# A change to a kernel

A Trainium2 kernel in raw Bass. Each change is traced through the code before it is run; then its result is given, and at the end why.

## The inputs

From the reference program:

~~~python
kernel_name = 'mk_seq_preln_d1_jaxref_r4_9e2440'
~~~

The reference program's inputs, by name, type and shape:

~~~text
L0_attn_x: float32 [2, 1024, 512]
L0_attn_wq: float32 [512, 512]
L0_attn_wk: float32 [512, 128]
L0_attn_wv: float32 [512, 128]
L0_attn_wo: float32 [512, 512]
L0_ffn_gate_W_packed: int32 [4096, 256]
L0_ffn_gate_scales: float32 [4096, 16]
L0_ffn_up_W_packed: int32 [4096, 256]
L0_ffn_up_scales: float32 [4096, 16]
L0_ffn_down_W_packed: int32 [512, 2048]
L0_ffn_down_scales: float32 [512, 128]
~~~

## The kernel

This version passes the check below. Parts that the changes do not touch are left out, as marked.

~~~python
from contextlib import ExitStack
import concourse.bass as bass
import numpy as np
from concourse import mybir
F32 = mybir.dt.float32
F32R = mybir.dt.float32r
BF16 = mybir.dt.bfloat16
FP8 = mybir.dt.float8e5
I32 = mybir.dt.int32
U32 = mybir.dt.uint32
ALU = mybir.AluOpType
ACT = mybir.ActivationFunctionType
AX_X = mybir.AxisListType.X
P = 128
B, T, D = 2, 1024, 512
HEADS, KV_HEADS, HD = 16, 4, 32
REP = HEADS // KV_HEADS
KV = KV_HEADS * HD
MLP, QBLOCK = 4096, 32
TILES = B * T // P
QT_TILES = T // P
DC = D // P
BANK = 512
EPS = 1e-5
MASKED = -1e30
VW = 2 * HD + 1
GELU_C, GELU_A = 0.7978845608028654, 0.044715
GROUP = 2 * P
GROUPS = MLP // GROUP
CHUNKS = B * T // BANK
WORDS = D // 2 * GROUP // P
CODE_SCALE = float(2 ** 14)
class Slots:
    def __init__(self, count, period, first, lag, lead=0):
        self.count, self.period, self.first, self.lag, self.lead = count, period, first, lag, lead
    def run(self, eng, emit):
        loops = (self.count - self.first) // self.period
        for j in range(-self.lead, self.first):
            emit(0, j)
        with eng.Fori(0, loops) as k:
            for j in range(self.first, self.first + self.period):
                emit(k, j)
        for j in range(self.first, self.count + self.lag - loops * self.period):
            emit(loops, j)
    def live(self, k, j):
        return not isinstance(k, int) or 0 <= self.period * k + j < self.count
def wait(eng, sem, value):
    if not isinstance(value, int) or value > 0:
        eng.wait_ge(sem, value)
def block_kernel(nc, x_in, wq_in, wk_in, wv_in, wo_in, rope_in, codes_in, scales_in, out):
    with ExitStack() as ctx:
        def sem(name):
            return ctx.enter_context(nc.semaphore(name))
        def in_scope(scope):
            return lambda name, cols, dt=F32: scope.enter_context(nc.sbuf_tensor(name, [P, cols], dt))
# ... lines 56 to 61 stand in the diff
        stats = sb("stats", 2 * 6)
        mean_var = sb("mean_var", 4 * 2)
        var_eps = sb("var_eps", 4)
        rstd = sb("rstd", 4)
        minus_half = sb("minus_half", 1)
        xn = [sb(f"xn{r}", D) for r in range(2)]
        lhs_hi = [sb(f"lhs_hi{r}", D, F32R) for r in range(2)]
        lhs_lo = [sb(f"lhs_lo{r}", D, F32R) for r in range(2)]
        neg_part = [sb(f"neg_part{r}", REP * 2) for r in range(2)]
        neg_max = sb("neg_max", REP)
        max_parts = [sb(f"max_parts{r}", REP * 2, F32R) for r in range(4)]
        inv_sum = [sb(f"inv_sum{r}", REP) for r in range(2)]
        with ExitStack() as scope_c:
            sb = in_scope(scope_c)
            q_nat = sb("q_nat", KV_HEADS * TILES * P)
            wo_hi = sb("wo_hi", DC * D, F32R)
            wo_lo = sb("wo_lo", DC * D, F32R)
# ... lines 79 to 90 stand in the diff
                    qk_raw = [sb(f"qk_raw{r}", D + KV) for r in range(2)]
                    by_cos = [sb(f"by_cos{r}", D + KV) for r in range(2)]
                    by_sin = [sb(f"by_sin{r}", D + KV) for r in range(2)]
# ... lines 94 to 100 stand in the diff
                probs_hi = [sb(f"probs_hi{r}", BANK, F32R) for r in range(4)]
                probs_lo = [sb(f"probs_lo{r}", BANK, F32R) for r in range(4)]
                out_t = [sb(f"out_t{r}", BANK) for r in range(2)]
                part_hi = [sb(f"part_hi{r}", P) for r in range(2)]
                part_lo = [sb(f"part_lo{r}", P) for r in range(2)]
                q_parts = [sb(f"q_parts{r}", REP * 4 * HD, F32R) for r in range(2)]
                q_stack = [sb(f"q_stack{r}", REP * P, F32R) for r in range(QT_TILES)]
            with ExitStack() as scope_d:
                sb = in_scope(scope_d)
                xt_hi = sb("xt_hi", DC * B * T, F32R)
                xt_lo = sb("xt_lo", DC * B * T, F32R)
# ... lines 112 to 119 left out
        sb = in_scope(ctx)
        wg_hi[1] = sb("wg_hi1", 6 * WORDS, F32R)
        wg_lo[1] = sb("wg_lo1", 6 * WORDS, F32R)
        act_hi = [sb(f"act_hi{r}", BANK, F32R) for r in range(4)]
        act_lo = [sb(f"act_lo{r}", BANK, F32R) for r in range(4)]
        y_buf = [sb(f"y_buf{r}", BANK) for r in range(2)]
        psum = ctx.enter_context(nc.psum_tensor("psum", [P, 8 * BANK], F32))
        def bank(n, cols=BANK, at=0):
            return psum[:, n * BANK + at:n * BANK + at + cols]
        x_in_dma = [sem("x_in_dma0"), sem("x_in_dma1")]
        w_dma, rope_dma, wo_dma = sem("w_dma"), sem("rope_dma"), sem("wo_dma")
        consts = sem("consts")
        w_hi_done, w_lo_done = sem("w_hi_done"), sem("w_lo_done")
        wo_hi_done, wo_lo_done = sem("wo_hi_done"), sem("wo_lo_done")
        a_stats, a_mean, a_veps, a_rstd, a_xn = (sem("a_" + n) for n in ("stats", "mean", "veps", "rstd", "xn"))
        a_xt_ps, a_xt_hi, a_xt_lo = sem("a_xt_ps"), sem("a_xt_hi"), sem("a_xt_lo")
        a_qkv_ps, a_qkv_sb, a_rope, a_rotated, a_k_hi, a_k_parts, a_kt_ps, a_kt_sb = (sem("a_" + n) for n in (
            "qkv_ps", "qkv_sb", "rope", "rotated", "k_hi", "k_parts", "kt_ps", "kt_sb"))
        b_q_hi, b_q_parts, b_qt_ps, b_qt_sb = sem("b_q_hi"), sem("b_q_parts"), sem("b_qt_ps"), sem("b_qt_sb")
        b_by_query, b_part_max, b_max, b_max_hi, b_max_parts, b_mt_ps, b_mt_sb = (sem("b_" + n) for n in (
            "by_query", "part_max", "max", "max_hi", "max_parts", "mt_ps", "mt_sb"))
# ... lines 141 to 147 stand in the diff
            c_xt_lo = (sem("c_" + n) for n in ("attn", "at_ps", "at_hi", "at_lo", "proj", "x", "stats", "mean",
                                               "veps", "rstd", "xn", "xt_ps", "xt_hi", "xt_lo"))
        codes_dma, scales_dma = sem("codes_dma"), sem("scales_dma")
        d_bits, d_w, d_w_hi, d_w_lo = sem("d_bits"), sem("d_w"), sem("d_w_hi"), sem("d_w_lo")
        d_gate, d_up, d_square, d_inner, d_tanh, d_gelu, d_y, d_y_hi, d_y_lo, d_down, d_acc = (
            sem("d_" + n) for n in ("gate", "up", "square", "inner", "tanh", "gelu", "y", "y_hi", "y_lo", "down",
                                    "acc"))
        out_dma = sem("out_dma")
        waits_of_pool, waits_of_dve = sem("waits_of_pool"), sem("waits_of_dve")
        passed = {}
        def wait_apart(eng, sem, value):
            wait(eng, sem, value)
            if not isinstance(value, int):
                eng.sem_inc(passed[eng.engine])
        def f32(ap):
# ... lines 163 to 176 stand in the diff
            i = max(i for i in range(QT_TILES) if FIRST_CHUNK[i] <= c)
            pair = k + j // PAIR_CHUNKS
            return pair, i, c - FIRST_CHUNK[i], QT_TILES * pair + i, PAIR_CHUNKS * k + j
        def unit_at(k, j):
            if not BS.live(k, j):
                return None
            pair, i, kb, u, _ = chunk(k, j)
            return (pair, i, u) if kb == 0 else None
        def units_before(k, j):
            if isinstance(k, int):
                j = min(j, PAIR_CHUNKS * (UNITS // QT_TILES - k))
                if PAIR_CHUNKS * k + j <= 0:
                    return 0
            return chunk(k, j - 1)[3] + 1
        def n_parts(i):
            return -(-(i + 1) * P // BANK)
        def pieces_of(i):
            out = []
            for c in range(n_parts(i)):
                keys = min((i + 1) * P - c * BANK, BANK)
                heads = min(REP, BANK // keys)
# ... lines 198 to 203 stand in the diff
            pair, i, kb, u, _ = chunk(k, j)
            p = [(PIECES_BEFORE[-1] * pair + n, n % 2, *rest) for n, rest in enumerate(pieces_of(i), PIECES_BEFORE[i])]
            return (pair, i, u), p[len(p) * kb // (i + 1):len(p) * (kb + 1) // (i + 1)], kb == i
        C = Slots(TILES, period=2, first=6, lag=4)
        GROUP_ITEMS = CHUNKS * 2
        DS = Slots(GROUPS * GROUP_ITEMS, period=2 * GROUP_ITEMS, first=GROUP_ITEMS, lag=2)
        PIECE_AT = {2: 0, 4: 1, 6: 2}
        def piece(k, j):
            if j % GROUP_ITEMS in PIECE_AT and DS.live(k, j + GROUP_ITEMS):
                m = PIECE_AT[j % GROUP_ITEMS]
                g = j // GROUP_ITEMS + 1
                return m, g % 2, 6 * k + 3 * g + m
# ... lines 216 to 222 stand in the diff
        @block.sync
        def _(sp):
            for u in range(TILES // 2):
                wait(sp, x_in_dma[u % 2], 16 * (u // 2))
                sp.dma_start(x_res[:, u * 2 * D:(u + 1) * 2 * D].rearrange("p (n d) -> p n d", n=2),
                             x_in[u * 2 * P:(u + 1) * 2 * P, :].rearrange("(n p) d -> p n d", p=P)
# ... lines 229 to 238 stand in the diff
                sp.dma_start(scales[:], scales_in[bass.ds(g, 1), :, :].rearrange("g s w -> (g s) w").unsqueeze(1)
                             .broadcast_to([P // 16, 16, 3 * WORDS])).then_inc(scales_dma, 16)
            load_group(0)
            with sp.Fori(1, GROUPS) as g:
                sp.wait_ge(d_w, g * 3)
                load_group(g)
            for j in range(CHUNKS):
                sp.wait_ge(d_acc, 4 * ((GROUPS - 1) * CHUNKS + j + 1))
                sp.dma_start(out[j * BANK:(j + 1) * BANK, :].rearrange("(n p) d -> p n d", p=P),
                             x_res[:, j * 4 * D:(j + 1) * 4 * D].rearrange("p (n d) -> p n d", n=4)
                             ).then_inc(out_dma, 16)
            sp.wait_ge(out_dma, 16 * CHUNKS)
        @block.gpsimd
        def _(pool):
            passed[pool.engine] = waits_of_pool
            pool.memset(minus_half[:], -0.5).then_inc(consts, 1)
            pool.memset(ident[:], 0.0).then_inc(consts, 1)
            pool.memset(ident_bf[:], 0.0).then_inc(consts, 1)
            pool.memset(causal[:], 0.0).then_inc(consts, 1)
            pool.memset(causal_t[:], 0.0).then_inc(consts, 1)
            for r in range(2):
                first = by_g(k_parts[r][:], P)[:, :, 0:HD]
                pool.memset(f32(first), 0.0).then_inc(consts, 1)
# ... lines 262 to 275 stand in the diff
                                   ALU.add).then_inc(veps_sem, 1)
                pool.wait_ge(veps_sem, t + 1)
                pool.tensor_tensor(rstd[:, r:r + 1], var_eps[:, r:r + 1], minus_half[:],
                                   ALU.pow).then_inc(rstd_sem, 1)
            def slot_a(k, j):
                t, r = A.period * k + j, j % 4
                if A.live(k, j):
                    inverse_deviation(t, r, a_mean, a_veps, a_rstd)
                if A.live(k, j - 3):
                    t, r = t - 3, (j - 3) % 2
                    wait_apart(pool, a_rope, t + 1)
                    wait_apart(pool, a_k_parts, t - 1)
                    cos, sin = (s[r][:].rearrange("p (h a d) -> p h a d", a=2, d=HD // 2) for s in (by_cos, by_sin))
                    q_out = q_nat[:].rearrange("p (g c) -> p g c", g=KV_HEADS)[:, :, bass.ds(t * P, P)]
                    k_out = k_nat[r][:].rearrange("p (h a d) -> p h a d", a=2, d=HD // 2)
                    for a in range(2):
                        pool.tensor_tensor(
                            q_out.rearrange("p g (h a d) -> p g h a d", a=2, d=HD // 2)[:, :, :, a, :],
                            cos[:, 0:HEADS, a, :].rearrange("p (g h) d -> p g h d", g=KV_HEADS),
                            sin[:, 0:HEADS, 1 - a, :].rearrange("p (g h) d -> p g h d", g=KV_HEADS), ALU.add)
# ... lines 296 to 300 left out
                    slots = k_parts[r][:].rearrange("p (g s d) -> p g s d", g=KV_HEADS, s=4)
                    k_in = k_nat[r][:].rearrange("p (g d) -> p g d", d=HD)
                    twice = k_nat[r][:].rearrange("p (g d) -> p g d", d=HD).unsqueeze(2).broadcast_to(
                        [P, KV_HEADS, 2, HD])
                    pool.tensor_copy(slots[:, :, 1:3, :], twice).then_inc(a_k_hi, 1)
                    pool.wait_ge(a_k_hi, t + 1)
                    pool.tensor_tensor(slots[:, :, 3, :], k_in, f32(slots[:, :, 1, :]),
                                       ALU.subtract).then_inc(a_k_parts, 1)
            A.run(pool, slot_a)
# ... lines 310 to 318 stand in the diff
                q_in = q_nat[:, bass.ds(u * P, P)].rearrange("p (h d) -> p h d", h=REP)
                pool.tensor_copy(slots[:, :, 1::2, :], q_in.unsqueeze(2).broadcast_to([P, REP, 2, HD])
                                 ).then_inc(b_q_hi, 1)
# ... lines 322 to 355 stand in the diff
                                           ALU.add).then_inc(b_out, 1)
            BS.run(pool, slot_b)
            pool.wait_ge(b_out, KV_HEADS * TILES)
            def weights_low(m, buf, n):
                pool.wait_ge(d_w_hi, n + 1)
                pool.tensor_tensor(columns(wg_lo[buf], m), w_full[:], f32(columns(wg_hi[buf], m)),
                                   ALU.subtract).then_inc(d_w_lo, 1)
            for m in range(3):
                weights_low(m, 0, m)
            def slot_c(k, j):
                t = 2 * k + j
                if C.live(k, j):
                    wait_apart(pool, c_at_ps, t - 1)
                    pool.tensor_copy(by_g(attn[j % 2][:], P),
                                     q_nat[:].rearrange("p (g c) -> p g c", g=KV_HEADS)[:, :, bass.ds(t * P, P)]
# ... lines 371 to 374 left out
            def slot_d(k, j):
                s = DS.period * k + j
                if p := piece(k, j):
                    weights_low(*p)
                if DS.live(k, j):
                    pool.wait_ge(d_y_hi, s + 1)
                    pool.tensor_tensor(act_lo[j % 4][:], y_buf[j % 2][:], f32(act_hi[j % 4][:]),
                                       ALU.subtract).then_inc(d_y_lo, 1)
# ... lines 383 to 396 stand in the diff
                    r = (j - 1) % 2
                    act.wait_ge(a_xt_ps, t)
                    wait(act, a_qkv_ps, t - 2)
                    act.activation(lhs_hi[r][:], bank(r), ACT.Copy).then_inc(a_xt_hi, 1)
                if A.live(k, j - 4):
                    act.wait_ge(a_kt_ps, t - 3)
                    act.activation(by_g(k_stack[:], B * T)[:, :, bass.ds((t - 4) * P, P)],
                                   by_g(bank(6 + j % 2), P), ACT.Copy).then_inc(a_kt_sb, 1)
                if A.live(k, j - 2):
# ... lines 406 to 418 stand in the diff
            def maxima_out(pair, i, u):
# ... lines 420 to 425 stand in the diff
                    queries_out(*unit)
                if BS.live(k, j):
                    pair, i, kb, u, n = chunk(k, j)
                    act.wait_ge(b_by_key, n + 1)
                    wait(act, b_pv, n - 3)
                    act.activation(probs[j % 4][:], bank(2 + j % 2), ACT.Exp).then_inc(b_exp, 1)
                    if j % 2 == 0:
                        act.wait_ge(b_exp, n + 1)
                        act.activation(probs_hi[j % 4][:], probs[j % 4][:], ACT.Copy).then_inc(b_hi[0], 1)
                if BS.live(k, j - 4):
                    pair, i, kb, u, n = chunk(k, j - 4)
                    if kb == i:
                        act.wait_ge(b_pv, n + 1)
                        wait(act, b_out_ps, u - 1)
                        act.activation(out_t[i % 2][0:VW, :], bank(4 + 3 * (i % 2))[0:VW, :],
                                       ACT.Copy).then_inc(b_out_sb, 1)
            BS.run(act, slot_b)
            def weights_high(m, buf, n):
                act.wait_ge(d_w, n + 1)
                act.activation(columns(wg_hi[buf], m), w_full[:], ACT.Copy).then_inc(d_w_hi, 1)
            for m in range(3):
                weights_high(m, 0, m)
            def slot_c(k, j):
                t = 2 * k + j
                if C.live(k, j - 1):
                    r = (j - 1) % 2
                    act.wait_ge(c_at_ps, t)
                    wait(act, c_proj, t - 2)
                    act.activation(lhs_hi[r][:], bank(r), ACT.Copy).then_inc(c_at_hi, 1)
                if C.live(k, j - 4):
                    act.wait_ge(c_xt_ps, t - 3)
                    act.activation(xt_hi[:].rearrange("p (c t) -> p c t", c=DC)[:, :, bass.ds((t - 4) * P, P)],
                                   bank(4 + j % 2).rearrange("p (c t) -> p c t", c=DC),
                                   ACT.Copy).then_inc(c_xt_hi, 1)
            C.run(act, slot_c)
            def slot_d(k, j):
                s = DS.period * k + j
                if DS.live(k, j):
                    y = y_buf[j % 2]
                    act.wait_ge(d_gate, s + 1)
                    wait(act, d_y_lo, s - 1)
                    act.activation(y[:], bank(j % 2), ACT.Square).then_inc(d_square, 1)
                    act.wait_ge(d_inner, s + 1)
                    act.activation(y[:], y[:], ACT.Tanh, scale=GELU_C * GELU_A).then_inc(d_tanh, 1)
                if p := piece(k, j):
                    wait(act, d_down, DS.period * k + j // GROUP_ITEMS * GROUP_ITEMS)
                    weights_high(*p)
                if DS.live(k, j):
                    act.wait_ge(d_y, s + 1)
                    wait(act, d_down, s - 3)
                    act.activation(act_hi[j % 4][:], y[:], ACT.Copy).then_inc(d_y_hi, 1)
            DS.run(act, slot_d)
        @block.vector
        def _(dve):
# ... lines 480 to 485 left out
            def normalise(t, r, r4, xn_sem):
                dve.tensor_scalar(xn[r][:], x_tile(t), mean_var[:, 2 * r4:2 * r4 + 1], rstd[:, r4:r4 + 1],
                                  ALU.subtract, ALU.mult).then_inc(xn_sem, 1)
            def slot_a(k, j):
                t = A.period * k + j
                if A.live(k, j):
                    wait_apart(dve, x_in_dma[j // 2 % 2], 16 * (k + j // 4 + 1))
# ... lines 493 to 499 stand in the diff
                    wait(dve, a_xt_ps, t - 2)
                    normalise(t - 1, (j - 1) % 2, (j - 1) % 4, a_xn)
# ... lines 502 to 507 stand in the diff
                            table = rope[:, bass.ds((t - 3) * 4 * HD + (2 * i + which) * HD, HD)]
                            last = dve.tensor_tensor(
                                dst[:, at:at + n * HD].rearrange("p (h d) -> p h d", d=HD),
                                qk_raw[r][:, at:at + n * HD].rearrange("p (h d) -> p h d", d=HD),
                                table.unsqueeze(1).broadcast_to([P, n, HD]), ALU.mult)
                    last.then_inc(a_rope, 1)
                if A.live(k, j - 1):
                    r = (j - 1) % 2
# ... lines 516 to 523 stand in the diff
                    dve.wait_ge(b_by_query, n + 1)
                    dve.tensor_reduce(
                        neg_part[i % 2][:].rearrange("p (h c) -> p h c", h=REP)[:, heads.start:heads.stop, c],
                        bank(r, len(heads) * keys).rearrange("p (h k) -> p h k", h=len(heads)), axis=AX_X,
                        op=ALU.max, negate=True).then_inc(b_part_max, 1)
                if last:
# ... lines 530 to 533 left out
                    wait(dve, b_mt_ps, u - 3)
                    both = max_parts[i % 4][:].rearrange("p (h s) -> p h s", h=REP)
                    dve.tensor_copy(both[:, :, 0], neg_max[:]).then_inc(b_max_hi, 1)
                    dve.wait_ge(b_max_hi, u + 1)
# ... lines 538 to 543 stand in the diff
                if BS.live(k, j - 1) and j % 2 == 0:
                    r = (j - 1) % 4
                    dve.wait_ge(b_exp, PAIR_CHUNKS * k + j)
                    dve.tensor_copy(probs_hi[r][:], probs[r][:]).then_inc(b_hi[1], 1)
# ... lines 548 to 555 stand in the diff
                        dve.wait_ge(b_out_ps, u + 1)
                        dve.reciprocal(inv[:], out3[:, :, VW - 1]).then_inc(b_inv, 1)
                        dve.wait_ge(b_inv, u + 1)
                        wait(dve, b_out, u - 1)
                        inv3 = inv[:].unsqueeze(2).broadcast_to([P, REP, HD])
                        for dst, at in ((part_hi, 0), (part_lo, HD)):
                            last = dve.tensor_tensor(dst[i % 2][:].rearrange("p (h d) -> p h d", h=REP),
                                                     out3[:, :, at:at + HD], inv3, ALU.mult)
                        last.then_inc(b_scaled, 1)
            BS.run(dve, slot_b)
            def unpack(m, n, group_count):
# ... lines 567 to 584 left out
                for nibble in range(2):
                    last = dve.scalar_tensor_tensor(w_full[:, nibble * WORDS:(nibble + 1) * WORDS],
# ... lines 587 to 591 left out
            def slot_c(k, j):
                t = 2 * k + j
                if C.live(k, j - 1):
                    r = (j - 1) % 2
                    dve.wait_ge(c_at_hi, t)
                    dve.tensor_tensor(lhs_lo[r][:], bank(r), f32(lhs_hi[r][:]), ALU.subtract).then_inc(c_at_lo, 1)
                if C.live(k, j - 3):
                    dve.wait_ge(c_rstd, t - 2)
                    wait(dve, c_xt_ps, t - 4)
                    normalise(t - 3, (j - 3) % 2, (j - 3) % 2, c_xn)
                if C.live(k, j - 4):
                    dve.wait_ge(c_xt_hi, t - 3)
                    dst, hi = (b[:].rearrange("p (c t) -> p c t", c=DC)[:, :, bass.ds((t - 4) * P, P)]
                               for b in (xt_lo, xt_hi))
                    dve.tensor_tensor(dst, bank(4 + j % 2).rearrange("p (c t) -> p c t", c=DC), f32(hi),
                                      ALU.subtract).then_inc(c_xt_lo, 1)
                if C.live(k, j - 2):
                    dve.wait_ge(c_proj, t - 1)
                    dve.tensor_tensor(x_tile(t - 2), x_tile(t - 2), bank(2 + j % 2), ALU.add).then_inc(c_x, 1)
# ... lines 611 to 613 left out
            def slot_d(k, j):
# ... lines 615 to 628 left out
                if j % 2 == 1 and DS.live(k, j - 2):
                    dve.wait_ge(d_down, s - 1)
                    for n in range(4):
                        tile = (j - 2) // 2 % CHUNKS * 4 + n
                        x = x_res[:, tile * D:(tile + 1) * D]
                        dve.tensor_tensor(x, x, bank(4 + n), ALU.add).then_inc(d_acc, 1)
            DS.run(dve, slot_d)
        @block.tensor
        def _(pe):
            pe.wait_ge(consts, CONSTS_A)
            pe.wait_ge(w_lo_done, 1)
            def split_product(dst, lhs, rhs, first=True, last=True, n=DC):
                for c in range(n):
                    for q, (a, b) in enumerate(((0, 0), (0, 1), (1, 0))):
                        mm = pe.matmul(dst, lhs(a, c), rhs(b, c), start=first and c == 0 and q == 0,
                                       stop=last and c == n - 1 and q == 2)
                return mm
            def slot_a(k, j):
                t = A.period * k + j
                if A.live(k, j - 1):
                    r = (j - 1) % 2
                    pe.wait_ge(a_xn, t)
                    wait(pe, a_xt_lo, t - 2)
                    for c in range(DC):
                        tr = pe.transpose(bank(r, P, c * P), xn[r][:, c * P:(c + 1) * P], ident[:])
                    tr.then_inc(a_xt_ps, 1)
                if A.live(k, j - 2):
                    r = j % 2
# ... lines 657 to 662 stand in the diff
                            lambda b, c: (w_hi, w_lo)[b][:, c * W + at:c * W + at + n])
                    mm.then_inc(a_qkv_ps, 1)
                if A.live(k, j - 4):
                    r = j % 2
                    pe.wait_ge(a_k_parts, t - 3)
                    wait(pe, a_kt_sb, t - 5)
                    for g in range(KV_HEADS):
                        tr = pe.transpose(bank(6 + r, P, g * P), f32(k_parts[r][:, g * P:(g + 1) * P]), ident[:])
                    tr.then_inc(a_kt_ps, 1)
            A.run(pe, slot_a)
            pe.wait_ge(a_kt_sb, TILES)
            def queries(pair, i, u, maxima_before):
                pe.wait_ge(b_q_parts, u + 1)
                wait(pe, b_qt_sb, u)
                wait(pe, b_mt_sb, maxima_before)
                for h in range(REP):
                    tr = pe.transpose(bank(5, P, h * P), f32(q_parts[i % 2][:, h * P:(h + 1) * P]), ident[:])
                tr.then_inc(b_qt_ps, 1)
            def maxima(pair, i, u, queries_before):
                pe.wait_ge(b_max_parts, u + 1)
# ... lines 683 to 690 stand in the diff
                for n, r, heads, c, at, keys in its_pieces:
                    pe.wait_ge(b_qt_sb, u + 1)
                    wait(pe, b_part_max, n - 1)
                    diagonal = at + keys == (i + 1) * P
                    for place, h in enumerate(heads):
                        mm = pe.matmul(bank(r, keys, place * keys), q_stack[i][:, h * P:(h + 1) * P],
                                       k_stack[:, bass.ds(pair * T + at, keys)], start=True, stop=not diagonal)
                        if diagonal:
                            mm = pe.matmul(bank(r, P, (place + 1) * keys - P), ident_bf[:], causal[:],
                                           start=False, stop=True)
                    mm.then_inc(b_by_query, 1)
            def slot_b(k, j):
                if BS.live(k, j):
                    pair, i, kb, u, n = chunk(k, j)
# ... lines 705 to 711 stand in the diff
                    if kb == i:
                        mm = pe.matmul(bank(2 + j % 2), ident_bf[:], causal_t[:], start=False, stop=True)
                    mm.then_inc(b_by_key, 1)
                unit, its_pieces, _ = pieces_at(k, j + LEAD_BY_QUERY)
                if unit:
                    scores_by_query(unit, its_pieces)
                if BS.live(k, j - 3):
                    pair, i, kb, u, n = chunk(k, j - 3)
# ... lines 720 to 726 stand in the diff
                        mm = pe.matmul(bank(4 + 3 * (i % 2))[0:VW, :], v_blocks[:, kb * VW:(kb + 1) * VW], part[r][:],
                                       start=kb == 0 and q == 0, stop=kb == i and q == 1)
                    mm.then_inc(b_pv, 1)
                if unit := unit_at(k, j + LEAD_MAXIMA):
# ... lines 731 to 738 stand in the diff
                        for h in range(REP):
                            tr = pe.transpose(bank(6, VW, h * VW), out_t[i % 2][0:VW, h * P:(h + 1) * P],
# ... lines 741 to 747 stand in the diff
                if C.live(k, j - 1):
                    r = (j - 1) % 2
                    pe.wait_ge(c_attn, t)
                    wait(pe, c_at_lo, t - 2)
                    for c in range(DC):
                        tr = pe.transpose(bank(r, P, c * P), attn[r][:, c * P:(c + 1) * P], ident[:])
                    tr.then_inc(c_at_ps, 1)
                if C.live(k, j - 2):
# ... lines 756 to 758 left out
                    wait(pe, c_x, t - 3)
                    mm = split_product(bank(2 + r), lambda a, c: (lhs_hi, lhs_lo)[a][r][:, c * P:(c + 1) * P],
                                       lambda b, c: (wo_hi, wo_lo)[b][:, c * D:(c + 1) * D])
                    mm.then_inc(c_proj, 1)
                if C.live(k, j - 4):
                    r = j % 2
                    pe.wait_ge(c_xn, t - 3)
                    wait(pe, c_xt_lo, t - 5)
                    for c in range(DC):
                        half, parity = c // 2, c % 2
                        tr = pe.transpose(bank(4 + r, P, c * P),
                                          xn[r][:, half * 2 * P + parity:(half + 1) * 2 * P:2], ident[:])
                    tr.then_inc(c_xt_ps, 1)
            C.run(pe, slot_c)
            pe.wait_ge(c_xt_lo, TILES)
            def slot_d(k, j):
                s = DS.period * k + j
                if DS.live(k, j):
                    g, chunk, half = j // GROUP_ITEMS, j // 2 % CHUNKS, j % 2
                    wait(pe, d_y, s - 1)
                    for m, done in ((0, d_gate), (1, d_up)):
                        if j % GROUP_ITEMS == 0:
                            pe.wait_ge(d_w_lo, 6 * k + 3 * g + m + 1)
                        split_product(
# ... lines 783 to 786 left out
                            lambda b, c: (xt_hi, xt_lo)[b][:, c * B * T + chunk * BANK:
                                                           c * B * T + (chunk + 1) * BANK]).then_inc(done, 1)
                if DS.live(k, j - 2):
                    i = j - 2
                    g, half = i // GROUP_ITEMS, i % 2
# ... lines 792 to 795 left out
                    for n in range(4):
                        if half == 0:
                            wait(pe, d_acc, 4 * (DS.period // 2 * k + i // 2 - 1) + n + 1)
                        mm = split_product(
                            bank(4 + n), lambda a, c: (act_hi, act_lo)[a][i % 4][:, n * P:(n + 1) * P],
                            lambda b, c: columns((wg_hi, wg_lo)[b][g % 2], 2)[:, half * WORDS:(half + 1) * WORDS],
                            first=half == 0, last=half == 1, n=1)
# ... lines 803 to 810 left out
def kernel(**inputs):
# ... lines 812 to 814 left out
    pair, blocks = P, GROUP // QBLOCK
# ... lines 816 to 836 left out
~~~

## The check

Each version is built for the chip and then run in the instruction-level simulator with its race detector on. The run must end, and the outputs must be finite and agree with the reference within bounds. A version can fail by a data race, a semaphore race, a deadlock, NaN or inf, wrong values, a read of memory that it has not written, or a refusal by the build. The simulator fills memory that was never written with NaN and refuses most reads of bytes that still belong to an earlier tile.

## Change 1, to the kernel above

~~~diff
--- before.py
+++ after.py
@@ -56,6 +56,7 @@
         sb = in_scope(ctx)
         x_res = sb("x_res", TILES * D)
         ident = sb("ident", P)
+        ident_r = sb("ident_r", P, F32R)
         ident_bf = sb("ident_bf", P, BF16)
         causal = sb("causal", P, BF16)
         causal_t = sb("causal_t", BANK, BF16)
@@ -79,12 +80,11 @@
             attn = [sb(f"attn{r}", D) for r in range(2)]
             with ExitStack() as scope_ab:
                 sb = in_scope(scope_ab)
-                v_nat = sb("v_nat", KV_HEADS * TILES * HD)
+                v_parts = sb("v_parts", KV_HEADS * TILES * VW, F32R)
                 k_stack = sb("k_stack", KV_HEADS * TILES * P, F32R)
                 with ExitStack() as scope_a:
                     sb = in_scope(scope_a)
                     W = D + 2 * KV
-                    w_raw = sb("w_raw", DC * W)
                     w_hi = sb("w_hi", DC * W, F32R)
                     w_lo = sb("w_lo", DC * W, F32R)
                     rope = sb("rope", TILES * 4 * HD)
@@ -94,7 +94,6 @@
                     k_nat = [sb(f"k_nat{r}", KV) for r in range(2)]
                     k_parts = [sb(f"k_parts{r}", 4 * KV, F32R) for r in range(2)]
                 sb = in_scope(scope_ab)
-                wo_raw = sb("wo_raw", DC * D)
                 k_blocks = sb("k_blocks", T, F32R)
                 v_blocks = sb("v_blocks", QT_TILES * VW, F32R)
                 probs = [sb(f"probs{r}", BANK) for r in range(4)]
@@ -141,7 +140,7 @@
         b_by_key, b_exp, b_pv = sem("b_by_key"), sem("b_exp"), sem("b_pv")
         b_hi = [sem("b_hi_even"), sem("b_hi_odd")]
         b_lo = [sem("b_lo_even"), sem("b_lo_odd")]
-        b_k_block, b_v_hi, b_v_block = sem("b_k_block"), sem("b_v_hi"), sem("b_v_block")
+        b_k_dma, b_v_dma = ([sem(f"b_{n}_dma{half}") for half in range(2)] for n in "kv")
         b_out_sb, b_out_ps, b_inv, b_scaled, b_out = (sem("b_" + n) for n in (
             "out_sb", "out_ps", "inv", "scaled", "out"))
         c_attn, c_at_ps, c_at_hi, c_at_lo, c_proj, c_x, c_stats, c_mean, c_veps, c_rstd, c_xn, c_xt_ps, c_xt_hi, \
@@ -163,14 +162,18 @@
             return ap.bitcast(F32)
         def by_g(ap, cols):
             return ap.rearrange("p (g c) -> p g c", g=KV_HEADS, c=cols)
+        w_raw = q_nat[:, 0:DC * W]
+        wo_raw = [t[:] for t in (*xn, *attn)]
         A = Slots(TILES, period=4, first=6, lag=4)
+        def v_part(t, part):
+            return by_g(v_parts[:], TILES * VW)[:, :, bass.ds(t * VW + part * HD, HD)]
         def x_tile(t):
             return x_res[:, bass.ds(t * D, D)]
         PAIR_CHUNKS = QT_TILES * (QT_TILES + 1) // 2
         UNITS = KV_HEADS * B * QT_TILES
-        BS = Slots(KV_HEADS * B * PAIR_CHUNKS, period=PAIR_CHUNKS, first=10, lag=7, lead=22)
-        LEAD_PARTS, LEAD_QUERIES, LEAD_QUERIES_SB = 20, 17, 16
-        LEAD_BY_QUERY, LEAD_MAXIMA, LEAD_MAXIMA_SB = 14, 4, 3
+        BS = Slots(KV_HEADS * B * PAIR_CHUNKS, period=PAIR_CHUNKS, first=10, lag=8, lead=25)
+        LEAD_PARTS, LEAD_QUERIES, LEAD_QUERIES_SB = 23, 20, 18
+        LEAD_BY_QUERY, LEAD_MAXIMA, LEAD_MAXIMA_SB = 16, 6, 4
         FIRST_CHUNK = [i * (i + 1) // 2 for i in range(QT_TILES + 1)]
         def chunk(k, j):
             c = j % PAIR_CHUNKS
@@ -198,6 +201,8 @@
                 out += [(range(h, h + heads), c, c * BANK, keys) for h in range(0, REP, heads)]
             return out
         PIECES_BEFORE = [sum(len(pieces_of(a)) for a in range(i)) for i in range(QT_TILES + 1)]
+        def wo_part(k, j):
+            return j + 8 if isinstance(k, int) and k == 0 and -8 <= j < DC - 8 else None
         def pieces_at(k, j):
             if not BS.live(k, j):
                 return None, [], False
@@ -216,7 +221,7 @@
             return None
         def columns(buf, m):
             return buf[:, m * 2 * WORDS:(m + 1) * 2 * WORDS]
-        CONSTS_A = 13
+        CONSTS_A = 15
         def half_count(k, j):
             return PAIR_CHUNKS // 2 * k + j // 2 + 1
         block = ctx.enter_context(nc.Block())
@@ -229,10 +234,11 @@
                              ).then_inc(x_in_dma[u % 2], 16)
             sp.wait_ge(a_kt_sb, TILES)
             sp.wait_ge(a_k_parts, TILES)
-            sp.dma_start(wo_raw[:].rearrange("p (c n) -> p c n", c=DC),
-                         wo_in.rearrange("(c p) n -> p c n", p=P)).then_inc(wo_dma, 16)
+            sp.wait_ge(a_rope, TILES)
+            for c in range(DC):
+                sp.dma_start(wo_raw[c], wo_in[c * P:(c + 1) * P, :]).then_inc(wo_dma, 16)
             sp.wait_ge(b_out, KV_HEADS * TILES)
-            sp.wait_ge(wo_lo_done, 1)
+            sp.wait_ge(wo_lo_done, DC)
             def load_group(g):
                 sp.dma_start(codes[:], codes_in[bass.ds(g, 1), :, :].rearrange("g p w -> (g p) w")
                              ).then_inc(codes_dma, 16)
@@ -262,14 +268,18 @@
             pool.wait_ge(consts, 7)
             for r in range(2):
                 pool.memset(f32(by_g(k_parts[r][:], P)[:, :, 0:2]), 1.0).then_inc(consts, 1)
-            for m in (ident, ident_bf):
-                pool.affine_select(out=m[:], in_=m[:], compare_op=ALU.not_equal, fill=1.0, base=0,
+            v_ones = v_parts[:].rearrange("p (b c) -> p b c", c=VW)[:, :, VW - 1:VW]
+            pool.memset(f32(v_ones), 1.0).then_inc(consts, 1)
+            for m in (ident[:], ident_bf[:]):
+                pool.affine_select(out=m, in_=m, compare_op=ALU.not_equal, fill=1.0, base=0,
                                    pattern=[[-1, P]], channel_multiplier=1).then_inc(consts, 1)
             pool.affine_select(out=causal[:], in_=causal[:], compare_op=ALU.is_ge, fill=MASKED, base=0,
                                pattern=[[-1, P]], channel_multiplier=1).then_inc(consts, 1)
             causal_t3 = causal_t[:].rearrange("p (h q) -> p h q", h=REP)
             pool.affine_select(out=causal_t3, in_=causal_t3, compare_op=ALU.is_ge, fill=MASKED, base=0,
                                pattern=[[0, REP], [1, P]], channel_multiplier=-1).then_inc(consts, 1)
+            pool.wait_ge(consts, CONSTS_A - 1)
+            pool.tensor_copy(ident_r[:], ident[:]).then_inc(consts, 1)
             def inverse_deviation(t, r, mean_sem, veps_sem, rstd_sem):
                 wait_apart(pool, mean_sem, t + 1)
                 pool.tensor_scalar(var_eps[:, r:r + 1], mean_var[:, 2 * r + 1:2 * r + 2], EPS, None,
@@ -310,9 +320,7 @@
             pool.wait_ge(a_kt_sb, TILES)
             for r in range(2):
                 pool.memset(f32(q_parts[r][:].rearrange("p (h c) -> p h c", h=REP)[:, :, 0:HD]), 0.0).then_inc(consts, 1)
-            v_ones = v_blocks[:].rearrange("p (b c) -> p b c", b=QT_TILES)[:, :, VW - 1:VW]
-            pool.memset(f32(v_ones), 1.0).then_inc(consts, 1)
-            pool.wait_ge(consts, CONSTS_A + 3)
+            pool.wait_ge(consts, CONSTS_A + 2)
             def query_parts(pair, i, u):
                 wait_apart(pool, b_qt_ps, u - 1)
                 slots = q_parts[i % 2][:].rearrange("p (h s d) -> p h s d", h=REP, s=4)
@@ -322,34 +330,31 @@
                 wait_apart(pool, b_q_hi, u + 1)
                 pool.tensor_tensor(slots[:, :, 2, :], q_in, f32(slots[:, :, 1, :]),
                                    ALU.subtract).then_inc(b_q_parts, 1)
-            def pair_block(pair, kb):
-                n = QT_TILES * pair + kb
-                pool.tensor_copy(k_blocks[:, kb * P:(kb + 1) * P], k_stack[:, bass.ds(pair * T + kb * P, P)]
-                                 ).then_inc(b_k_block, 1)
-                v_in = v_nat[:, bass.ds(pair * QT_TILES * HD + kb * HD, HD)]
-                v_hi = v_blocks[:, kb * VW:kb * VW + HD]
-                pool.tensor_copy(v_hi, v_in).then_inc(b_v_hi, 1)
-                wait_apart(pool, b_v_hi, n + 1)
-                pool.tensor_tensor(v_blocks[:, kb * VW + HD:kb * VW + 2 * HD], v_in, f32(v_hi),
-                                   ALU.subtract).then_inc(b_v_block, 1)
+            def load_blocks(pair, half):
+                for dst, src, cols, done in ((k_blocks, k_stack, P, b_k_dma), (v_blocks, v_parts, VW, b_v_dma)):
+                    n = QT_TILES // 2 * cols
+                    pool.dma_start(dst[:, half * n:(half + 1) * n],
+                                   src[:, bass.ds((2 * pair + half) * n, n)]).then_inc(done[half], 16)
+            pool.wait_ge(a_rope, TILES)
+            for half in range(2):
+                load_blocks(0, half)
             def slot_b(k, j):
                 if unit := unit_at(k, j + LEAD_PARTS):
                     query_parts(*unit)
-                if isinstance(k, int) and -QT_TILES <= PAIR_CHUNKS * k + j < 0:
-                    pair_block(0, PAIR_CHUNKS * k + j + QT_TILES)
                 if BS.live(k, j - 1) and j % 2 == 1:
                     r = (j - 1) % 4
                     n = PAIR_CHUNKS * k + j - 1
                     pool.wait_ge(b_hi[0], half_count(k, j - 1))
                     pool.tensor_tensor(probs_lo[r][:], probs[r][:], f32(probs_hi[r][:]),
                                        ALU.subtract).then_inc(b_lo[0], 1)
-                if BS.live(k, j - 4):
+                if BS.live(k, j - 4) and BS.live(k, j - 4 + PAIR_CHUNKS):
                     pair, i, kb, u, n = chunk(k, j - 4)
-                    if i == QT_TILES - 1 and BS.live(k, j - 4 + PAIR_CHUNKS):
-                        wait_apart(pool, b_pv, n + 1)
-                        pair_block(pair + 1, kb)
-                if BS.live(k, j - 7):
-                    pair, i, kb, u, n = chunk(k, j - 7)
+                    half = kb // (QT_TILES // 2)
+                    if i == QT_TILES - 1 and kb % (QT_TILES // 2) == QT_TILES // 2 - 1:
+                        pool.wait_ge(b_pv, n + 1)
+                        load_blocks(pair + 1, half)
+                if BS.live(k, j - 8):
+                    pair, i, kb, u, n = chunk(k, j - 8)
                     if kb == i:
                         wait_apart(pool, b_scaled, u + 1)
                         pool.tensor_tensor(q_nat[:, bass.ds(u * P, P)], part_hi[i % 2][:], part_lo[i % 2][:],
@@ -383,14 +388,14 @@
             DS.run(pool, slot_d)
         @block.scalar
         def _(act):
-            w3 = w_raw[:].rearrange("p (c n) -> p c n", c=DC)
+            w3 = w_raw.rearrange("p (c n) -> p c n", c=DC)
             for src, at, n in ((wq_in, 0, D), (wk_in, D, KV), (wv_in, D + KV, KV)):
                 act.dma_start(w3[:, :, at:at + n], src.rearrange("(c p) n -> p c n", p=P)).then_inc(w_dma, 16)
             for b in range(B):
                 act.dma_start(rope[:].rearrange("p (b n c) -> p b n c", b=B, n=QT_TILES)[:, b],
                               rope_in.rearrange("(n p) c -> p n c", p=P)).then_inc(rope_dma, 16)
             act.wait_ge(w_dma, 48)
-            act.activation(w_hi[:], w_raw[:], ACT.Copy).then_inc(w_hi_done, 1)
+            act.activation(w_hi[:], w_raw, ACT.Copy).then_inc(w_hi_done, 1)
             def slot_a(k, j):
                 t = A.period * k + j
                 if A.live(k, j - 1):
@@ -406,13 +411,11 @@
                     r = j % 2
                     act.wait_ge(a_qkv_ps, t - 1)
                     wait(act, a_rope, t - 3)
-                    act.activation(by_g(v_nat[:], TILES * HD)[:, :, bass.ds((t - 2) * HD, HD)],
+                    act.activation(v_part(t - 2, 0),
                                    by_g(bank(3 + 2 * r, KV, KV), HD), ACT.Copy)
                     act.activation(qk_raw[r][:], psum[:, (2 + 2 * r) * BANK:(2 + 2 * r) * BANK + D + KV],
                                    ACT.Copy).then_inc(a_qkv_sb, 1)
             A.run(act, slot_a)
-            act.wait_ge(wo_dma, 16)
-            act.activation(wo_hi[:], wo_raw[:], ACT.Copy).then_inc(wo_hi_done, 1)
             def queries_out(pair, i, u):
                 act.wait_ge(b_qt_ps, u + 1)
                 act.activation(q_stack[i][:], bank(5), ACT.Copy).then_inc(b_qt_sb, 1)
@@ -420,6 +423,9 @@
                 act.wait_ge(b_mt_ps, u + 1)
                 act.activation(q_stack[i][0:2, :], psum[0:2, 5 * BANK:6 * BANK], ACT.Copy).then_inc(b_mt_sb, 1)
             def slot_b(k, j):
+                if (c := wo_part(k, j)) is not None:
+                    act.wait_ge(wo_dma, 16 * DC)
+                    act.activation(wo_hi[:, c * D:(c + 1) * D], wo_raw[c], ACT.Copy).then_inc(wo_hi_done, 1)
                 if unit := unit_at(k, j + LEAD_MAXIMA_SB):
                     maxima_out(*unit)
                 if unit := unit_at(k, j + LEAD_QUERIES_SB):
@@ -493,7 +499,7 @@
                     moments(t, j % 2, j % 4, a_stats, a_mean)
                 if j == 0 and isinstance(k, int) and k == 0:
                     dve.wait_ge(w_hi_done, 1)
-                    dve.tensor_tensor(w_lo[:], w_raw[:], f32(w_hi[:]), ALU.subtract).then_inc(w_lo_done, 1)
+                    dve.tensor_tensor(w_lo[:], w_raw, f32(w_hi[:]), ALU.subtract).then_inc(w_lo_done, 1)
                     dve.wait_ge(rope_dma, 32)
                 if A.live(k, j - 1):
                     dve.wait_ge(a_rstd, t)
@@ -502,6 +508,8 @@
                 if A.live(k, j - 3):
                     r = (j - 3) % 2
                     dve.wait_ge(a_qkv_sb, t - 2)
+                    v_ps = by_g(bank(3 + 2 * r, KV, KV), HD)
+                    dve.tensor_tensor(v_part(t - 3, 1), v_ps, f32(v_part(t - 3, 0)), ALU.subtract)
                     wait(dve, a_rotated, t - 4)
                     for i, (at, n) in enumerate(((0, HEADS), (D, KV_HEADS))):
                         for which, dst in enumerate((by_cos[r], by_sin[r])):
@@ -516,8 +524,6 @@
                     dve.wait_ge(a_xt_hi, t)
                     dve.tensor_tensor(lhs_lo[r][:], bank(r), f32(lhs_hi[r][:]), ALU.subtract).then_inc(a_xt_lo, 1)
             A.run(dve, slot_a)
-            dve.wait_ge(wo_hi_done, 1)
-            dve.tensor_tensor(wo_lo[:], wo_raw[:], f32(wo_hi[:]), ALU.subtract).then_inc(wo_lo_done, 1)
             def row_maxima(unit, its_pieces, last):
                 pair, i, u = unit
                 for n, r, heads, c, at, keys in its_pieces:
@@ -538,6 +544,11 @@
                     dve.tensor_tensor(both[:, :, 1], neg_max[:], f32(both[:, :, 0]),
                                       ALU.subtract).then_inc(b_max_parts, 1)
             def slot_b(k, j):
+                if (c := wo_part(k, j)) is not None:
+                    part = slice(c * D, (c + 1) * D)
+                    dve.wait_ge(wo_hi_done, c + 1)
+                    dve.tensor_tensor(wo_lo[:, part], wo_raw[c], f32(wo_hi[:, part]),
+                                      ALU.subtract).then_inc(wo_lo_done, 1)
                 unit, its_pieces, last = pieces_at(k, j + LEAD_BY_QUERY)
                 if unit:
                     row_maxima(unit, its_pieces, last)
@@ -548,8 +559,8 @@
                     dve.wait_ge(b_hi[1], half_count(k, j - 1))
                     dve.tensor_tensor(probs_lo[r][:], probs[r][:], f32(probs_hi[r][:]),
                                       ALU.subtract).then_inc(b_lo[1], 1)
-                if BS.live(k, j - 6):
-                    pair, i, kb, u, n = chunk(k, j - 6)
+                if BS.live(k, j - 7):
+                    pair, i, kb, u, n = chunk(k, j - 7)
                     if kb == i:
                         out3 = bank(6, REP * VW).rearrange("p (h c) -> p h c", h=REP)
                         inv = inv_sum[i % 2]
@@ -657,6 +668,7 @@
                     pe.wait_ge(a_xt_hi, t - 1)
                     pe.wait_ge(a_xt_lo, t - 1)
                     wait(pe, a_qkv_sb, t - 3)
+                    wait(pe, a_rope, t - 3)
                     for dst, at, n in ((bank(2 + 2 * r), 0, D), (bank(3 + 2 * r, 2 * KV), D, 2 * KV)):
                         mm = split_product(
                             dst, lambda a, c: (lhs_hi, lhs_lo)[a][r][:, c * P:(c + 1) * P],
@@ -683,8 +695,8 @@
                 wait(pe, b_qt_sb, queries_before)
                 wait(pe, b_mt_sb, u)
                 for h in range(REP):
-                    tr = pe.transpose(psum[0:2, 5 * BANK + h * P:5 * BANK + (h + 1) * P],
-                                      f32(max_parts[i % 4][:, 2 * h:2 * h + 2]), ident[:])
+                    tr = pe.matmul(psum[0:2, 5 * BANK + h * P:5 * BANK + (h + 1) * P],
+                                   max_parts[i % 4][:, 2 * h:2 * h + 2], ident_r[:], start=True, stop=True)
                 tr.then_inc(b_mt_ps, 1)
             def scores_by_query(unit, its_pieces):
                 pair, i, u = unit
@@ -705,7 +717,7 @@
                     if kb == 0:
                         pe.wait_ge(b_mt_sb, u + 1)
                     if kb == i:
-                        pe.wait_ge(b_k_block, QT_TILES * pair + kb + 1)
+                        pe.wait_ge(b_k_dma[kb // (QT_TILES // 2)], 16 * (pair + 1))
                     wait(pe, b_exp, n - 1)
                     mm = pe.matmul(bank(2 + j % 2), k_blocks[:, kb * P:(kb + 1) * P], q_stack[i][:],
                                    start=True, stop=kb != i)
@@ -720,7 +732,7 @@
                     if kb == 0:
                         wait(pe, b_out_sb, u - 1)
                     if kb == i:
-                        pe.wait_ge(b_v_block, QT_TILES * pair + kb + 1)
+                        pe.wait_ge(b_v_dma[kb // (QT_TILES // 2)], 16 * (pair + 1))
                     r = (j - 3) % 4
                     pe.wait_ge(b_lo[r % 2], half_count(k, j - 3))
                     for q, part in enumerate((probs_hi, probs_lo)):
@@ -731,8 +743,8 @@
                     maxima(*unit, units_before(k, j + LEAD_QUERIES))
                 if unit := unit_at(k, j + LEAD_QUERIES):
                     queries(*unit, units_before(k, j + LEAD_MAXIMA + 1))
-                if BS.live(k, j - 5):
-                    pair, i, kb, u, n = chunk(k, j - 5)
+                if BS.live(k, j - 6):
+                    pair, i, kb, u, n = chunk(k, j - 6)
                     if kb == i:
                         pe.wait_ge(b_out_sb, u + 1)
                         wait(pe, b_scaled, u)
@@ -741,7 +753,7 @@
                                               ident[0:VW, 0:VW])
                         tr.then_inc(b_out_ps, 1)
             BS.run(pe, slot_b)
-            pe.wait_ge(wo_lo_done, 1)
+            pe.wait_ge(wo_lo_done, DC)
             pe.wait_ge(b_out, KV_HEADS * TILES)
             def slot_c(k, j):
                 t = 2 * k + j
~~~

### Trace

1. The diff, hunk by hunk.
   - `ident_r` added (F32R, 512 B).
   - `v_nat` becomes `v_parts` (4160 columns). `w_raw` and `wo_raw` lose their allocations.
   - `b_k_block`, `b_v_hi`, `b_v_block` become `b_k_dma[2]`, `b_v_dma[2]`.
   - `w_raw` aliases `q_nat[:, 0:3072]`. `wo_raw` aliases xn0, xn1, attn0, attn1. `v_part` added.
   - `BS` takes lag 8, lead 25. Leads become 23/20/18 and 16/6/4.
   - `wo_part` added, `CONSTS_A` = 15. SP loads wo in four DMAs.
   - Pool: ones into `v_parts`, `ident_r` copy, `load_blocks` DMAs in place of copies.
   - Act and DVE: v hi and v lo go into `v_parts`, and wo is split into four parts inside phase B.
   - PE: a new `a_rope` wait, maxima by matmul on `ident_r`, DMA waits, and the out transpose at j-6.

2. Space. Always live: x_res 32768, ident to causal_t 2560, small stats 116, xn and lhs 12288, maxima buffers 240, total 47972. `scope_c`: 32768+8192+8192+4096 = 53248, giving 101220. `v_parts` 16640 and `k_stack` 32768 give 150628. Phase B adds 4096+2080+8192+8192+8192+4096+2048+4096+16384 = 57376, giving 208004. The Trainium skill gives about 208 KiB usable, so a little under 5,000 B remain. Phase A adds 53248 to 150628: 203876. Some phase D allocations are left out; phase D grows by only 512 B.

3. Constants. Five memsets and two `k_parts` memsets make 7. Ones make 9, `v_ones` 10, four selects 14, `ident_r` 15. `pool.wait_ge(consts, CONSTS_A - 1)` is 14, PE waits 15, and `CONSTS_A + 2` = 17 after two `q_parts` memsets. All agree.

4. Is `w_raw` overwritten early in `q_nat`? Pool writes `q_nat` for tile 0 after `a_rope` 1. That follows `a_qkv_sb`, then `a_qkv_ps`, then `w_lo_done`, which follows DVE's read and, through `w_hi_done`, Act's read. Closed.

5. `wo_raw` on xn and attn: SP first waits `a_kt_sb` 16, which follows PE's last xn transpose. Act waits `16 * DC` = 64, the full sum of four DMAs. DVE alone rewrites xn in phase C, after its own `wo_lo` work. Pool writes attn after `b_out`, downstream of DVE's `b_scaled`.

6. v parts. PE puts v in bank 3+2r, columns 128 to 255. Act's hi copy precedes `a_qkv_sb`, and DVE waits `a_qkv_sb, t - 2` before reading hi and the bank. PE reuses that bank for tile t-2 after `wait(pe, a_rope, t - 3)`, meaning tile t-4 is finished. No overlap.

7. Block DMAs. For pair p, half h, k columns start at (2p+h)*512 and v columns at (2p+h)*260, matching the stacks. Both sides are F32R. The Trainium skill's DMA page says a float32r destination always casts and a cast needs GpSimd issue; `pool.dma_start` satisfies it. A reload waits `b_pv` of i=7, kb=3 or 7, so PE's reads are over and its earlier waits consumed the previous 16.

8. Maxima matmul: lhsT [128,2], rhs `ident_r` [128,128], both F32R, out [2,128] in bank 5. Each `start=True` clears only bits, and the four column ranges are disjoint. Values survive.

9. Now the leads. PE order in slot j: by_key chunk j, scores j+16, pv j-3, `maxima` for the unit starting at j+6, `queries` for the unit starting at j+20, out transpose. Act order: `maxima_out` at j+4, `queries_out` at j+18, then the exp of chunk j after `act.wait_ge(b_by_key, n + 1)`. Bank 5 results issued in PE slot s are therefore evacuated in Act slot s+2. Can PE wait on an evacuation that Act reaches only after a later PE slot?

10. `maxima` waits `b_qt_sb` for `units_before(k, j + LEAD_QUERIES)`, queries issued no later than slot s-1. Act serves those in slot s+1, before exp s+1, and needs only by_key up to chunk s, already issued. That closes.

11. `queries` waits `wait(pe, b_mt_sb, maxima_before)` with `units_before(k, j + LEAD_MAXIMA + 1)`, so maxima issued in the same slot s are included. Act serves them in slot s+2, behind exp s+1. This matters where one slot has both. Unit starts modulo 36 are 0, 1, 3, 6, 10, 15, 21, 28. The gap is 20-6 = 14. Pairs with gap 14: 1 to 15, and 28 to 42, which is 6 modulo 36.

12. First occurrence is s = -5: maxima of unit 1, queries of unit 5. Act slots -5 and -4 have no live exp, so Act reaches `maxima_out` in slot -3. It passes.

13. Next is s = 22 (k=0, j=22, inside the Fori). PE runs `maxima` for chunk 28, unit 7, then `queries` for chunk 42, pair 1, i=3, unit 11. The wait value is `units_before(k, 29)`: chunk 28 is unit 7, so `b_mt_sb` must reach 8. The only increment of `b_mt_sb` is in `maxima_out`, and the eighth comes in Act slot 24 (24+4 = 28). Act slot 23 first executes exp of chunk 23, waiting for `b_by_key` 24. PE issues that increment at the head of slot 23, after the blocked wait. PE waits for Act, and Act waits for PE.

14. Would the earlier leads also close a cycle? With 4/3 and 17/16, Act served in slot s+1 before exp s+1, needing only by_key s. The extra slot between 6 and 4 creates the cycle. No unseen line can reorder it, since both waits and both slot orders are printed.

15. Remaining: `wo_part` uses slots -8 to -5, with Act first and DVE waiting c+1, which is live. `wo_lo_done` reaches 4 for PE and SP. No earlier fault appears.

16. Ranking: the cycle at slot 22 depends on no timing and occurs in the first pair's loop. The accesses in steps 4 to 8 are ordered. The forecast is a hang, with PE stopped on `b_mt_sb` >= 8 and Act on `b_by_key` >= 24.

Verdict before the run: it deadlocks (chance of passing: 3 in 100).

### Result

The version deadlocked.

~~~text
DeadlockException: Deadlock detected!
simulate(): machine quiescent with 15 timeline(s) still parked — deadlock:
  Core 0: ACT waits for PE, PE waits for ACT.
  The program has branches, so an instruction said to be still to come may never run.
  Core 0: ACT is stuck at I-1437 (EventSemaphore, just before kernel.py:437): b_by_key (Sem137) is 23 and must be >= 24. PE I-4827 (Matmult, kernel.py:722) adds 1 on each pass of its loop, and PE is stuck in that loop at I-5133; 61 more instructions would add to it.
  Core 0: PE is stuck at I-5133 (Matmult, kernel.py:691): b_mt_sb (Sem136) is 7 and must be >= 8. ACT I-1325 (Activation, kernel.py:424) adds 1 on each pass of its loop, and ACT is stuck in that loop at I-1437; 10 more instructions would add to it.
  Core 0: PL is stuck at I-617 (TensorTensor, kernel.py:348): b_hi_even (Sem140) is 12 a
~~~

## Trying a fix

Step 13 found this cycle: ACT holds `b_by_key` 23 of 24, PE holds `b_mt_sb` 7 of 8. A repair must empty bank 5 one slot after PE fills it. Both `_SB` leads move: starts 15 and 28 would block ACT's `maxima_out` ahead of `queries_out` if only `LEAD_MAXIMA_SB` did.

~~~diff
--- before.py
+++ after.py
@@ -173,6 +173,6 @@
         UNITS = KV_HEADS * B * QT_TILES
         BS = Slots(KV_HEADS * B * PAIR_CHUNKS, period=PAIR_CHUNKS, first=10, lag=8, lead=25)
-        LEAD_PARTS, LEAD_QUERIES, LEAD_QUERIES_SB = 23, 20, 18
-        LEAD_BY_QUERY, LEAD_MAXIMA, LEAD_MAXIMA_SB = 16, 6, 4
+        LEAD_PARTS, LEAD_QUERIES, LEAD_QUERIES_SB = 23, 20, 19
+        LEAD_BY_QUERY, LEAD_MAXIMA, LEAD_MAXIMA_SB = 16, 6, 5
         FIRST_CHUNK = [i * (i + 1) // 2 for i in range(QT_TILES + 1)]
         def chunk(k, j):
~~~

Maxima of PE slot 22 now leave bank 5 in ACT slot 23, before the exp that needs `b_by_key` 24; `queries_out` follows in the same slot. ACT reaches slot 23 with chunk 22 scored, so both waits close. `q_stack` is still rewritten after its last reads, behind `b_qt_ps`. Space and counts stay the same. The remaining risk is a fault in later loops or phase C that the hang hid, such as the block DMAs or the aliased buffers. Chance of passing: 84 in 100.

The patched version passed the check.

The pass confirms that emptying bank 5 one slot after issue closes the loop and that no second fault lay behind it in the simulator; the patched version was not run on a chip. It cures the fault and gives up the change's extra slot of slack before both evacuations. "A repair must empty bank 5 one slot after PE fills it" is too strong: a gap of 17 between `LEAD_QUERIES` and `LEAD_MAXIMA` matches no two unit starts modulo 36. No run tested either lead alone.

## Why change 1 failed

The deciding rule comes from the code: both engines block in program order, so a wait may only name work that the other engine reaches without needing anything issued after that wait. Before the change, one slot between issue and evacuation kept to this. The Trainium skill says matmuls stay in program order and lists unsatisfiable waits as a cause of hangs, so a chip would hang too (not run).

The trace in hindsight. Steps 9, 11 and 13 decided it: they found the two-slot evacuation, the wait that includes same-slot maxima, and the collision in slot 22. Step 12 rightly let the earlier collision at slot -5 pass, since no exp is live there; the run got beyond it. Step 14 rightly cleared the old distance of one slot, and the patched version restores that distance with the new issue leads. The sum in step 2 recounts to 208004 B, and the build did not refuse the space.

To carry over. When a change to a software pipeline moves the leads between issue and evacuation, list every slot in which one user of a bank waits for the evacuation of another, and check whether the consumer engine must first wait for work that the blocked engine issues only after that wait.
